# A change to a kernel

A Trainium2 kernel in raw Bass. Each change is traced through the code before it is run; then its result is given, and at the end why.

## The inputs

From the reference program:

~~~python
kernel_name = 'mk_prb_d2_jaxref_r8_1ff470'
~~~

The reference program's inputs, by name, type and shape:

~~~text
L0_attn_x: float32 [32, 256, 128]
L0_attn_Wq: float32 [128, 128]
L0_attn_bq: float32 [128]
L0_attn_Wk: float32 [128, 128]
L0_attn_bk: float32 [128]
L0_attn_Wv: float32 [128, 128]
L0_attn_bv: float32 [128]
L0_attn_Wo: float32 [128, 128]
L0_attn_bo: float32 [128]
L0_attn_g: float32 [16]
L0_attn_Wg1: float32 [64, 128]
L0_attn_bg1: float32 [64]
L0_attn_Wg2: float32 [16, 64]
L0_attn_bg2: float32 [16]
L0_ffn_Wr1: float32 [128, 32]
L0_ffn_br1: float32 [32]
L0_ffn_Wr2: float32 [32, 8]
L0_ffn_br2: float32 [8]
L0_ffn_Ws1: float32 [128, 512]
L0_ffn_bs1: float32 [512]
L0_ffn_Ws2: float32 [512, 128]
L0_ffn_bs2: float32 [128]
L0_ffn_We1: float32 [8, 128, 512]
L0_ffn_be1: float32 [8, 512]
L0_ffn_We2: float32 [8, 512, 128]
L0_ffn_be2: float32 [8, 128]
L1_attn_A_re: float32 [128, 64]
L1_attn_A_im: float32 [128, 64]
L1_attn_log_dt: float32 [128]
L1_attn_C_re: float32 [128, 64]
L1_attn_C_im: float32 [128, 64]
L1_attn_D: float32 [128]
L1_attn_W_out: float32 [128, 256]
L1_attn_b_out: float32 [256]
L1_attn_gamma: float32 [128]
L1_attn_beta: float32 [128]
L1_ffn_attn_nw: float32 [128]
L1_ffn_attn_nb: float32 [128]
L1_ffn_wg: float32 [128, 8]
L1_ffn_inter_w: float32 [8, 128, 512]
L1_ffn_inter_b: float32 [8, 512]
L1_ffn_output_w: float32 [8, 512, 128]
L1_ffn_output_b: float32 [8, 128]
L1_ffn_res_inter_w: float32 [128, 512]
L1_ffn_res_inter_b: float32 [512]
L1_ffn_res_output_w: float32 [512, 128]
L1_ffn_res_output_b: float32 [128]
L1_ffn_res_coef: float32 [128, 2]
~~~

## The kernel

This version passes the check below. Parts that the changes do not touch are left out, as marked.

~~~python
from contextlib import ExitStack, contextmanager
import numpy as np
import concourse.bass as bass
from concourse import mybir
F32 = mybir.dt.float32
F16 = mybir.dt.float16
ALU = mybir.AluOpType
ACT = mybir.ActivationFunctionType
AX = mybir.AxisListType
P = 128
B, T, D = 32, 256, 128
TOKENS = B * T
TILES = TOKENS // P
H, DK = 16, 8
HG = 64
E = 8
EA = E + 1
INTER = 512
KI = INTER // P
# ... lines 20 to 22 left out
GROUP = 4
GROUPS = TILES // GROUP
GN = GROUP * P
# ... lines 26 to 28 left out
LOW = 16
# ... lines 30 to 33 left out
LOT = 256
LOTS = (2 * TOKENS // LOT + E, TOKENS // LOT)
UNROLL = 4
# ... lines 37 to 39 left out
P_DOWN = INTER
P_BIAS = P_DOWN + KI * D
P_OUT = P_BIAS + KI
PACK = P_OUT + D
# ... lines 44 to 59 left out
    def __init__(self, engine, sem, first=0):
        self.engine, self.sem, self.first, self.n = engine, sem, first, 0
# ... lines 62 to 94 left out
def build(nc, a, out):
    with ExitStack() as ctx:
        def sb(name, shape, dt=F32):
            return ctx.enter_context(nc.sbuf_tensor(name, shape, dt))
        ps = ctx.enter_context(nc.psum_tensor("ps", [P, 8, 512], F32))
# ... lines 100 to 130 left out
        m["packs"] = sb("packs", [P, E, PACK])
# ... lines 132 to 135 left out
        with ExitStack() as layer:
            m["toeplitz"] = layer.enter_context(nc.sbuf_tensor("toeplitz", [P, LEAD, CH, T], F32))
            shared0_and_gate1(nc, a, m)
            middle(nc, a, m, out)
def first(nc, a, m, out):
    ps, cst, stream, xT, ident = m["ps"], m["cst"], m["stream"], m["xT"], m["ident"]
# ... lines 142 to 149 left out
    PRODUCT_BANK = (7, 5, 6, 7)
    LOADS = 8
    COUNTS = (1, 2)
    with ExitStack() as ctx:
# ... lines 154 to 172 left out
        hidden = sb("hidden", [HG + R1 + 1, 2, GN])
# ... lines 174 to 186 left out
        before = spare[:, n:2 * n].rearrange("p (e t) -> p e t", e=E)
# ... lines 188 to 191 left out
        sem, block = ctx.enter_context(stage(nc, "k_",
            ("s4_loaded", "cst_loaded", "rows_loaded", "w_loaded", "dt", "args", "expo", "sine", "pair", "pick",
                "dcol", "turned_pair", "copied", "product", "product_out", "zeroed", "cleaned", "blank", "chain",
                "ones", "power", "moments", "rstd", "xn_ready", "turned", "xT_ready", "hidden_ready", "relu_ready",
                "gelu_done", "logits", "routed", "weighed", "gate", "gated", "mask", "counts") + tuple(f"x{i}" for i in range(LOADS))))
# ... lines 197 to 201 left out
        def store_kernel(sp):
            sp.wait_ge(sem["product_out"], ROUNDS)
            for h in range(8):
                own = slice(LOW * h, LOW * h + LOW)
                sp.dma_start(m["kernel_dram"][h::8, 0:T].rearrange("g (i j) -> i g j", j=LOW),
                                 product[own, :, own]).then_inc(m["kernel_stored"], 16)
        @block.sync
        def _(sp):
            sp.dma_start(s4[:, :], a["s4"]).then_inc(sem["s4_loaded"], 16)
            for i in range(LOADS):
                some = slice(i * per_load, (i + 1) * per_load)
# ... lines 213 to 226 left out
        def _(pool):
# ... lines 228 to 236 left out
            pool.memset(hidden[HG + R1:HG + R1 + 1, :, :], 1.0).then_inc(sem["ones"], 1)
# ... lines 238 to 248 left out
        def _(act):
# ... lines 250 to 276 left out
            def take_xT(g):
                act.wait_ge(sem["turned"], g + 1)
                act.copy(xT[:, columns(g)], ps[:, g % 2, :]).then_inc(sem["xT_ready"], 1)
            def activate(g):
                u = g % 2
                act.wait_ge(sem["hidden_ready"], g + 1)
# ... lines 283 to 300 left out
            act.wait_ge(sem["routed"], 1)
# ... lines 302 to 304 left out
            act.wait_ge(sem["routed"], 2)
# ... lines 306 to 309 left out
        def _(dve):
            c = Chain(dve, sem["chain"])
            tt, ts, stt = dve.tensor_tensor, dve.tensor_scalar, dve.scalar_tensor_tensor
# ... lines 313 to 317 left out
            dve.tensor_copy(dcol[:, :, LOW - 1], skip.broadcast_to([P, 8])).then_inc(sem["dcol"], 1)
# ... lines 319 to 322 left out
            ts(decay[:, 1, :], are, dt1[:, :], float(LOW), ALU.mult, ALU.mult).then_inc(sem["args"], 1)
# ... lines 324 to 332 left out
            ts(phase[:, :, :], phase[:, :, :], edge, -edge, ALU.min, ALU.max).then_inc(sem["args"], 1)
# ... lines 334 to 379 left out
            def measure(g):
# ... lines 381 to 390 left out
                ts(rstd[:, u, :], mv[:, u, :, 1], EPS, None, ALU.add).then_inc(sem["moments"], 1)
# ... lines 392 to 398 left out
            def choose_first():
                c.link(dve.tensor_reduce(v[0][:, :], logits, AX.X, ALU.max))
                tt(z[:, :, :], logits, wide(v[0][:, :]), ALU.subtract).then_inc(sem["routed"], 1)
            def choose_two():
# ... lines 403 to 411 left out
                tt(v[2][:, :], v[1][:, :], v[0][:, :], ALU.subtract).then_inc(sem["routed"], 1)
# ... lines 413 to 435 left out
            def weigh_two():
                dve.wait_ge(sem["weighed"], 2)
                c.link(ts(v[3][:, :], v[2][:, :], 1.0, None, ALU.add))
# ... lines 439 to 442 left out
            wide = lambda t: t.unsqueeze(2).broadcast_to([P, TILES, E])
# ... lines 444 to 459 left out
            c.did(ts(m["gate"][:, :], m["gate"][:, :], gs[:, :], None, ALU.mult))
# ... lines 461 to 463 left out
        def _(pe):
# ... lines 465 to 474 left out
            def multiply(r):
# ... lines 476 to 478 left out
                for k in range(4):
                    g = 4 * r + k
                    bank = ps[:, PRODUCT_BANK[r], P * k:P * k + P]
                    lo, hi = (pairT[:, part, 8 * g:8 * g + 8, :].rearrange("p h i -> p (h i)") for part in range(2))
                    pe.matmul(bank, hi, lo, start=True, stop=False)
                    ins = pe.matmul(bank, pick[:, g, :, :].rearrange("p h i -> p (h i)"),
                                    dcol[:, :, :].rearrange("p h j -> p (h j)"), start=False, stop=True)
                ins.then_inc(sem["product"], 1)
            def turn(g):
# ... lines 488 to 492 left out
                ins.then_inc(sem["turned"], 1)
            def make_hidden(g):
# ... lines 495 to 498 left out
                pe.matmul(ps[0:HG + R1, 2 + u, :], w[:, :], xT[:, columns(g)], start=True, stop=True)\
                  .then_inc(sem["hidden_ready"], 1)
            def make_logits(g):
                u = g % 2
                pe.wait_ge(sem["relu_ready"], g + 1)
                for k in range(GROUP):
                    n = E * (g * GROUP + k)
                    ins = pe.matmul(ps[:, 4, n:n + E], hidden[HG:HG + R1 + 1, u, P * k:P * k + P],
# ... lines 507 to 529 left out
def first_of(c, dve, mask, value, best, tmp, jrev):
    wide = lambda t: t.unsqueeze(2).broadcast_to([P, TILES, E])
# ... lines 532 to 536 left out
def softmax_parts(c, dve, act_done, args_ready, logits, top, z, total):
    wide = lambda t: t.unsqueeze(2).broadcast_to(list(z.shape))
# ... lines 539 to 544 left out
def attention(nc, a, m):
    ps, stream, xT, ident, ident16 = m["ps"], m["stream"], m["xT"], m["ident"], m["ident16"]
    QUADS = H // 4
    OUT0, IN, PV, OUT1 = 4, 5, 6, 7
    with ExitStack() as ctx:
# ... lines 550 to 565 left out
        sem, block = ctx.enter_context(stage(nc, "a_",
            ("loaded", "v_zero", "v_ready", "qk_projected", "qk_ready", "v_projected", "v_taken", "squared", "summed",
                "seeds", "seeded", "newton", "rooted", "normal", "highs", "stacked", "q_turned", "k_turned", "q_taken", "k_taken", "scores",
                "probs", "pv", "oT_ready", "out_turned", "rsum", "on_ready", "on_turned", "onT_ready", "mixed", "added",
                "scattered")))
# ... lines 571 to 575 left out
        def _(sp):
            sp.dma_start(wqkv[:, :], a["wqkv"]).then_inc(sem["loaded"], 16)
            sp.dma_start(wo[:, :], a["wo"]).then_inc(sem["loaded"], 16)
            sp.dma_start(m["packs"][:, :, :], a["experts0"][:, 0:E, :]).then_inc(m["packs_loaded"], 16)
            sp.dma_start(m["pack0"][:, :], a["experts0"][:, E, :]).then_inc(m["pack0_loaded"], 16)
        @block.tensor
        def _(pe):
            def project_qk(b):
                if has(b - 3):
                    pe.wait_ge(sem["v_taken"], b - 2)
                elif b:
# ... lines 587 to 599 left out
            def turn_stack(which):
                bank = ps[:, IN, :].bitcast(F16)
                for g in range(4):
                    for t in range(2):
                        ins = pe.transpose(bank[:, g * T + t * P:g * T + t * P + P],
# ... lines 605 to 646 left out
            def turn_out(b):
                pe.wait_ge(sem["oT_ready"], 2 * b + 2)
                if b:
                    pe.wait_ge(sem["added"], b)
# ... lines 651 to 699 left out
            pe.wait_ge(sem["loaded"], 32)
# ... lines 701 to 725 left out
        def _(pool):
# ... lines 727 to 736 left out
            def scatter(b, n):
                pool.wait_ge(sem["probs"], b * PAIRS + 2 * n + 1)
                scatter_tile(pool, m, 0, 2 * b + n // 2, n % 2).then_inc(sem["scattered"], 16)
# ... lines 740 to 751 left out
            pool.wait_ge(sem["scattered"], 16 * 2 * TILES)
        @block.vector
        def _(dve):
# ... lines 755 to 761 left out
            def take_qk(b):
                dve.wait_ge(sem["qk_projected"], b + 1)
                wide = rows[:, R_BQKV:R_BQKV + 2 * D].unsqueeze(1).broadcast_to([P, 2, 2 * D])
                dve.tensor_tensor(qk[:, b % 2, :, :], ps[:, IN, :].rearrange("p (t n) -> p t n", t=2), wide, ALU.add)\
                   .then_inc(sem["qk_ready"], 1)
            def take_v(b):
# ... lines 768 to 770 left out
                wide = rows[:, R_BQKV + 2 * D:R_BQKV + 3 * D].rearrange("p (h d) -> p h d", d=DK)\
                    .unsqueeze(1).broadcast_to([P, 2, H, DK])
# ... lines 773 to 775 left out
            def squares(b):
# ... lines 777 to 779 left out
                dve.tensor_reduce(rn[:, b % 2, :], sq[:, :, :].rearrange("p t (h d) -> p (t h) d", d=DK),
                                  AX.X, ALU.add).then_inc(sem["summed"], 1)
            def seed(b):
                dve.wait_ge(sem["summed"], b + 1)
                first_guess(Chain(dve, sem["seeds"], b * SEED_STEPS), rn[:, b % 2, :], guess[:, :], root[:, b % 2, :])
                dve.engine_nop().then_inc(sem["seeded"], 1)
            def unit(b):
                dve.wait_ge(sem["rooted"], b + 1)
                dve.tensor_tensor(sq[:, :, :].rearrange("p t (h d) -> p (t h) d", d=DK),
                                  qk[:, b % 2, :, :].rearrange("p t (h d) -> p (t h) d", d=DK),
                                  root[:, b % 2, :].unsqueeze(2).broadcast_to([P, 4 * H, DK]),
                                  ALU.mult).then_inc(sem["normal"], 1)
            def halves():
                for which in range(2):
                    high = (slice(0, 4, 2), slice(0, 4, 3))[which]
                    low = (slice(1, 4, 2), slice(1, 3))[which]
                    for t in range(2):
                        wide = sq[:, t, D * which:D * which + D].rearrange("p (h d) -> p h d", d=DK)\
                            .unsqueeze(2).broadcast_to([P, H, 2, DK])
                        yield stack[which][:, t * H:t * H + H, :, :], high, low, wide
            def cut_high(b):
                dve.wait_ge(sem["normal"], b + 1)
# ... lines 802 to 806 left out
            def cut_low(b):
                dve.wait_ge(sem["highs"], b + 1)
                for s, high, low, wide in halves():
                    ins = dve.tensor_tensor(s[:, :, low, :], wide, s[:, :, 0:1, :].broadcast_to([P, H, 2, DK]),
# ... lines 811 to 817 left out
            def normalise(b):
                dve.wait_ge(sem["out_turned"], b + 1)
                o = [ps[:, bank, :].rearrange("p (h e) -> p h e", e=VW) for bank in (OUT0, OUT1)]
# ... lines 821 to 824 left out
                for t in range(2):
                    ins = dve.tensor_tensor(on[:, t, :].rearrange("p (h d) -> p h d", d=DK), o[t][:, :, 0:DK],
                                            rsum[:, t, :].unsqueeze(2).broadcast_to([P, H, DK]), ALU.mult)
# ... lines 828 to 832 left out
            def add(b):
                dve.wait_ge(sem["mixed"], b + 1)
                s = stream[:, 2 * b:2 * b + 2, :]
                dve.tensor_tensor(s, s, ps[:, OUT1, 0:T].rearrange("p (t d) -> p t d", d=D), ALU.add)\
                   .then_inc(sem["added"], 1)
# ... lines 838 to 872 left out
    pe.matmul(m["ps"][:, banks[1], :], ones[:, :], flat, start=True, stop=True).then_inc(sem["counts"], 1)
# ... lines 874 to 876 left out
        ins = dve.tensor_tensor_scan(before[:, e, :], ones[:, 0:TILES], totals[:, e, :], 0.0, ALU.mult, ALU.add)
# ... lines 878 to 886 left out
def grouped(nc, a, m, layer):
    ps, ident = m["ps"], m["ident"]
# ... lines 889 to 891 left out
    with ExitStack() as ctx:
        def sb(name, shape, dt=F32):
            return ctx.enter_context(nc.sbuf_tensor(f"{name}_{layer}", shape, dt))
        packs = m["packs"]
        own = sb("own", [P, UNROLL, PACK])
# ... lines 897 to 899 left out
        hidden = sb("slot_h", [P, 2, KI, LOT])
# ... lines 901 to 904 left out
        sem, block = ctx.enter_context(stage(nc, f"r{layer}_",
            ["loaded", "own_ready", "turned", "x_ready", "upped", "hidden_ready", "downed",
                "first_ready", "picked", "weight_ready", "biased", "y_ready", "y_seen", "y_free",
# ... lines 908 to 911 left out
        def _(sp):
            sp.dma_start(nwb[:, :], a["nwb"]).then_inc(sem["loaded"], 16)
            with sp.Fori(0, lots // UNROLL) as i:
                for j in range(UNROLL):
                    sp.wait_ge(sem["downed"], i * UNROLL + j + 1)
# ... lines 917 to 923 left out
        def _(dve):
            def get_own(t, j):
                dve.wait_ge(sem["downed"], t + 1)
                e = dve.value_load(m["table_int"][0:1, bass.ds(t, 1)], min_val=0, max_val=E - 1)
                dve.tensor_copy(own[:, j, :], packs[:, bass.ds(e, 1), :].rearrange("p e n -> p (e n)"))\
# ... lines 929 to 941 left out
            def take_x(t, j):
                dve.wait_ge(sem["turned"], t + 1)
# ... lines 944 to 949 left out
                ins.then_inc(sem["x_ready"], 1)
            def put_y(t, j):
                dve.wait_ge(sem["weight_ready"], t + UNROLL + 1)
                dve.wait_ge(sem["downed"], t + UNROLL + 1)
                dve.tensor_tensor(y[:, j, :, :], ps[:, 6 + j % 2, 0:HALVES * D].rearrange("p (h d) -> p h d", d=D),
                                  own[:, j, P_OUT:PACK].unsqueeze(1).broadcast_to([P, HALVES, D]),
# ... lines 956 to 959 left out
                ins.then_inc(sem["y_ready"], 1)
            dve.sem_inc(sem["x_ready"], 2)
            dve.sem_inc(sem["y_ready"], 2)
            dve.sem_inc(sem["weight_ready"], UNROLL)
            dve.wait_ge(sem["loaded"], 16)
# ... lines 965 to 967 left out
        def _(pool):
            pool.sem_inc(sem["y_free"], UNROLL)
            def send(t, j):
                pool.wait_ge(sem["y_ready"], t + 3)
# ... lines 972 to 982 left out
        def _(pe):
            pe.sem_inc(sem["downed"], UNROLL)
            pe.sem_inc(sem["upped"], 4)
            def turn(t, j):
                pe.wait_ge(sem[f"rows{j}"], rows_loaded(t, j))
                pe.wait_ge(sem["x_ready"], t + 1)
                for h in range(HALVES):
                    ins = pe.transpose(ps[:, 4 + j % 2, P * h:P * h + P], rows[:, j, h, 0:D], ident)
                ins.then_inc(sem["turned"], 1)
            def make_hidden(t, j):
                pe.wait_ge(sem["x_ready"], t + 3)
                pe.wait_ge(sem["own_ready"], t + 1)
                pe.wait_ge(sem["hidden_ready"], t + 1)
                for k in range(KI):
                    ins = pe.matmul(ps[:, 2 * (j % 2) + k // 2, (k % 2) * LOT:(k % 2) * LOT + LOT],
                                    own[:, j, P * k:P * k + P], xs[:, j % 2, :], start=True, stop=True)
                    if k % 2 == 1:
                        ins.then_inc(sem["upped"], 1)
            def make_out(t, j):
                pe.wait_ge(sem["hidden_ready"], t + 3)
                pe.wait_ge(sem["y_ready"], t + 1)
                for h in range(HALVES):
                    for k in range(KI):
                        n = INTER + D * k
                        ins = pe.matmul(ps[:, 6 + j % 2, P * h:P * h + P], hidden[:, j % 2, k, P * h:P * h + P],
                                        own[:, j, n:n + D], start=(k == 0), stop=(k == KI - 1))
                ins.then_inc(sem["downed"], 1)
            staggered(pe, [(turn, 0), (make_hidden, 1), (make_out, 2)], lots, UNROLL)
            pe.wait_ge(m["pack0_loaded"], 16)
            for g in range(2):
                for k in range(KI):
# ... lines 1014 to 1018 left out
        def _(act):
            act.sem_inc(sem["hidden_ready"], 2)
            def activate(t, j):
                act.wait_ge(sem["downed"], t + UNROLL - 1)
                for k in range(KI):
                    if k % 2 == 0:
                        act.wait_ge(sem["upped"], t * 2 + (k // 2 + 5))
                    ins = act.activation(hidden[:, j % 2, k, :],
                                         ps[:, 2 * (j % 2) + k // 2, (k % 2) * LOT:(k % 2) * LOT + LOT],
                                         act_func, bias=own[:, j, P_BIAS + k:P_BIAS + k + 1])
                ins.then_inc(sem["hidden_ready"], 1)
            staggered(act, [(activate, 0)], lots, UNROLL)
            act.wait_ge(m["pack0_loaded"], 16)
            for g in range(2):
                for k in range(KI):
                    act.wait_ge(sem["lead_upped"], g * KI + k + 1)
                    act.activation(m["h"][:, g, k, :], ps[:, k, :], ACT.Silu,
                                   bias=m["pack0"][:, P_BIAS + k:P_BIAS + k + 1]).then_inc(sem["lead_hidden"], 1)
def shared0_and_gate1(nc, a, m):
    ps, stream, xT, ident, z = m["ps"], m["stream"], m["xT"], m["ident"], m["xn"]
    pack = m["pack0"]
    BUFFERS = 2
    EARLY = 12
    with ExitStack() as ctx:
# ... lines 1043 to 1045 left out
        hidden = m["h"]
        result = sb("result", [P, GROUP, D])
        routed = sb("routed", [P, BUFFERS, 2, GROUP, D])
# ... lines 1049 to 1053 left out
        sem, block = ctx.enter_context(stage(nc, "e0_",
            ("loaded", "upped", "hidden_ready", "downed", "bias_ready", "summed", "chain", "consumed",
                "raised", "roots", "xn_ready", "z_ready", "turned", "aT_ready", "logits", "kept")
            + tuple(f"routed{u}" for u in range(BUFFERS))))
# ... lines 1058 to 1061 left out
        def _(sp):
            sp.dma_start(wg[:, :], a["wg"]).then_inc(sem["loaded"], 16)
            sp.dma_start(nwb[:, :], a["nwb"]).then_inc(sem["loaded"], 16)
            for g in range(GROUPS):
                if g >= BUFFERS:
                    sp.wait_ge(sem["consumed"], g - BUFFERS + 1)
                for c in range(2):
                    sp.dma_start(routed[:, g % BUFFERS, c, :, :], y[c][:, tiles(g), :])\
                      .then_inc(sem[f"routed{g % BUFFERS}"], 16)
# ... lines 1071 to 1073 left out
        def _(pool):
            def shift(g):
                pool.wait_ge(sem["kept"], g + 1)
                some = stream[:, tiles(g), :]
                pool.tensor_tensor(some, some, m["rows"][:, R_BETA:R_BETA + D].unsqueeze(1)
                                   .broadcast_to([P, GROUP, D]), ALU.add)
# ... lines 1080 to 1090 left out
        def _(pe):
            def make_hidden(g, ks):
                for k in ks:
                    if g:
                        pe.wait_ge(sem["hidden_ready"], (g - 1) * KI + k + 1)
                    pe.matmul(ps[:, k, :], pack[:, P * k:P * k + P], xT[:, columns(g)],
                              start=True, stop=True).then_inc(sem["upped"], 1)
            def make_out(g):
                pe.wait_ge(sem["hidden_ready"], (g + 1) * KI)
                if g:
                    pe.wait_ge(sem["summed"], g)
                for t in range(GROUP):
                    for k in range(KI):
                        n = P_DOWN + D * k
                        ins = pe.matmul(ps[:, 4, P * t:P * t + P], hidden[:, g % 2, k, P * t:P * t + P],
                                        pack[:, n:n + D], start=(k == 0), stop=(k == KI - 1))
                ins.then_inc(sem["downed"], 1)
            def turn(g):
# ... lines 1109 to 1112 left out
                    ins = pe.transpose(ps[:, 6, P * k:P * k + P], z[:, g * GROUP + k, :], ident)
                ins.then_inc(sem["turned"], 1)
            def make_logits(g):
                pe.wait_ge(sem["aT_ready"], g + 1)
                bank, g0 = (7, 0) if g < EARLY else (5, EARLY)
                for k in range(GROUP):
                    n = (E + 2) * ((g - g0) * GROUP + k)
                    first = g * GN + P * k
# ... lines 1121 to 1127 stand in the diff
                if g >= 2:
# ... lines 1129 to 1134 stand in the diff
                    make_out(g)
        @block.scalar
        def _(act):
            def activate(g, ks):
                if g >= 2 and 0 in ks:
                    act.wait_ge(sem["downed"], g - 1)
                for k in ks:
                    act.wait_ge(sem["upped"], g * KI + k + 1)
                    act.activation(hidden[:, g % 2, k, :], ps[:, k, :], ACT.Silu,
                                   bias=pack[:, P_BIAS + k:P_BIAS + k + 1]).then_inc(sem["hidden_ready"], 1)
            def normalise_again(g):
                act.wait_ge(sem["xn_ready"], g + 1)
                u = g % 2
                for k in range(GROUP):
                    ins = act.activation(z[:, g * GROUP + k, :], xn[:, u, k, :], ACT.Identity,
                                         bias=m["zero"][:, 0:1], scale=roots[:, u, 1, k:k + 1])
                ins.then_inc(sem["z_ready"], 1)
            def take_aT(g):
                act.wait_ge(sem["turned"], g + 1)
# ... lines 1154 to 1163 stand in the diff
                    activate(g + 1, range(2, KI))
                if 1 <= g <= GROUPS:
                    normalise_again(g - 1)
        @block.vector
        def _(dve):
            c = Chain(dve, sem["chain"])
            tt, ts = dve.tensor_tensor, dve.tensor_scalar
            def add_routed(g):
                r = routed[:, g % BUFFERS]
                dve.wait_ge(sem[f"routed{g % BUFFERS}"], 32 * (g // BUFFERS + 1))
                c.link(tt(r[:, 0], r[:, 0], r[:, 1], ALU.add))
                tt(stream[:, tiles(g), :], stream[:, tiles(g), :], r[:, 0], ALU.add).then_inc(sem["consumed"], 1)
            def normalise(g):
# ... lines 1177 to 1180 left out
                for k in range(GROUP):
                    ins = ts(xn[:, u, k, :], stream[:, g * GROUP + k, :], mv[:, u, k, 0:1],
# ... lines 1183 to 1187 left out
            def take_logits(bank, first, end):
                dve.wait_ge(sem["logits"], end)
                dve.tensor_copy(m["weights"][:, first * GROUP:end * GROUP, 0:E + 2],
                                ps[:, bank, 0:(end - first) * GROUP * (E + 2)].rearrange("p (k e) -> p k e", e=E + 2))
            def add_and_measure(g):
                u = g % 2
                dve.wait_ge(sem["downed"], g + 1)
                tt(result[:, :, :], ps[:, 4, :].rearrange("p (k d) -> p k d", d=D),
                   out_bias[:, :].unsqueeze(1).broadcast_to([P, GROUP, D]), ALU.add).then_inc(sem["summed"], 1)
                dve.wait_ge(sem["summed"], g + 1)
# ... lines 1198 to 1206 left out
                raised, own = spread[:, u, 0, :], spread[:, u, 1, :]
                c.link(ts(raised, mv[:, u, :, 1], EPS, None, ALU.add))
                c.link(dve.reciprocal(own, raised))
                c.link(tt(own, own, mv[:, u, :, 1], ALU.mult))
                ts(own, own, EPS_NW, None, ALU.add).then_inc(sem["raised"], 1)
            dve.wait_ge(m["pack0_loaded"], 16)
            tt(out_bias[:, :], pack[:, P_OUT:PACK], m["rows"][:, R_BO:R_BO + D], ALU.add)\
# ... lines 1214 to 1227 left out
        ins = dve.bn_stats(stats[:, k, :], tile_of(source, first + k))
# ... lines 1229 to 1232 left out
        ins = dve.bn_aggr(mv[:, k, :], stats[:, k, :])
# ... lines 1234 to 1248 left out
def middle(nc, a, m, out):
    ps, stream, xT, ident, rows, cst = m["ps"], m["stream"], m["xT"], m["ident"], m["rows"], m["cst"]
    weights, z0, toeplitz, pack = m["weights"], m["xn"], m["toeplitz"], m["pack0"]
    y = m["y"].rearrange("p (t h) -> p t h", h=D)
    CHUNKS, QUADS = D // CH, CH // 4
    SHARED_OUT = 3
    CONV, TURNED = (4, 5), (6, 7)
    GLU_TURN, GLU = (4, 7), (5, 6)
# ... lines 1257 to 1262 stand in the diff
        def sb(name, shape, dt=F32):
            return ctx.enter_context(nc.sbuf_tensor(name, shape, dt))
        hidden = m["h"]
        result = sb("result1", [P, GROUP, D])
        xc = sb("xc", [P, 2, CH, 2, B])
        yb = sb("yb", [P, 2, QUADS, T])
        w_out = sb("w_out", [P, 2 * D])
        nwb = sb("nwb1", [P, 2])
# ... lines 1271 to 1281 left out
        before = m["y"][:, 2048:2560].rearrange("p (e t) -> p e t", e=E)
# ... lines 1283 to 1287 left out
        n = ROW_BUFFERS * GROUP * ROW
        xs = xT[:, n:n + 2 * GN].rearrange("p (u n) -> p u n", u=2)
        n += 2 * GN
        routed = xT[:, n:n + SENDS * GN].rearrange("p (u k d) -> p u k d", u=SENDS, d=D)
        where = sb("where1", [P, SENDS, GROUP], mybir.dt.int32)
        share = sb("share1", [P, SENDS, GROUP])
        slots = m["slot_dram"][1][0:TOKENS, :].rearrange("(g p k) d -> g p (k d)", p=P, k=GROUP)
        final = out[0:TOKENS, :].rearrange("(t p) d -> p t d", p=P)
# ... lines 1296 to 1306 stand in the diff
            sp.dma_start(pack[:, :], a["experts1"][:, E, :]).then_inc(sem["loaded"], 16)
            sp.dma_start(w_out[:, :], a["w_out"]).then_inc(sem["loaded"], 16)
            sp.dma_start(nwb[:, :], a["nwb"]).then_inc(sem["loaded"], 16)
            for q in range(LEAD, CHUNKS):
                sp.wait_ge(sem["convolved"], q - LEAD + 1)
                load_toeplitz(sp, m, q)
            def store(g):
                sp.wait_ge(sem["added"], g + 1)
                sp.dma_start(final[:, tiles(g), :], stream[:, tiles(g), :]).then_inc(sem["stored"], 16)
            def load_rows(r):
                if r >= ROW_BUFFERS:
                    sp.wait_ge(sem["x_ready"], r - ROW_BUFFERS + 1)
                sp.dma_start(rows1[:, r % ROW_BUFFERS, :, :].rearrange("p k d -> p (k d)"), slots[r, :, :])\
                  .then_inc(sem[f"rows{r % ROW_BUFFERS}"], 16)
            def load_pack(e):
                sp.dma_start(m["packs"][:, e, :], a["experts1"][:, e, :]).then_inc(sem[f"pack{e}"], 16)
            for g in range(GROUPS - 6):
                store(g)
            sp.wait_ge(sem["scattered"], 16 * TILES)
            sp.wait_ge(sem["upped"], GROUPS // 2 * KI)
# ... lines 1327 to 1339 left out
            sp.wait_ge(sem["stored"], 16 * GROUPS)
        @block.gpsimd
        def _(pool):
            def take_chunk(q):
                if q >= 2:
                    pool.wait_ge(sem["convolved"], q - 1)
                for t in range(2):
                    ins = pool.tensor_tensor(
                        xc[:, q % 2, :, t, :], z0[:, t::2, q * CH:q * CH + CH].rearrange("p b c -> p c b"),
                        m["ratio"][:, t::2].unsqueeze(1).broadcast_to([P, CH, B]), ALU.mult)
                ins.then_inc(sem["xc_ready"], 1)
            def scatter(first, n):
                pool.wait_ge(sem["slots"], 1)
                for t in range(first, first + n):
                    scatter_tile(pool, m, 1, t, 0).then_inc(sem["scattered"], 16)
# ... lines 1355 to 1359 left out
            def add(g):
                pool.wait_ge(sem["scaled"], g + 1)
                pool.wait_ge(sem["evicted"], g + 1)
                some = stream[:, tiles(g), :]
                pool.tensor_tensor(some, some, z[:, g % 3, :, :], ALU.add).then_inc(sem["added"], 1)
# ... lines 1365 to 1374 left out
                if g >= 3:
                    add(g - 3)
                if done < TILES:
                    scatter(done, 3)
                    done += 3
                    if done + 3 > TILES:
                        scatter(done, TILES - done)
                        done = TILES
# ... lines 1383 to 1390 stand in the diff
            for j in range(SENDS):
                pool.wait_ge(sem[f"sent{j}"], 16 * GROUP * len(range(j, GROUPS, SENDS)))
        @block.tensor
        def _(pe):
            def convolve(q):
                pe.wait_ge(m[f"toeplitz{q % LEAD}"], 16 * (q // LEAD + 1))
                pe.wait_ge(sem["xc_ready"], q + 1)
                if q >= 2:
                    pe.wait_ge(sem["yb_ready"], q - 1)
                for k in range(QUADS):
                    bank = ps[:, CONV[q % 2], k * T:k * T + T]
                    for r in range(4):
                        pe.matmul(bank[32 * r:32 * r + 32, :], xc[:, q % 2, 4 * k + r, 0, :],
                                  toeplitz[:, q % LEAD, 4 * k + r, :], start=True, stop=False,
                                  tile_position=(0, 32 * r), skip_group_check=True)
                    for r in range(4):
                        ins = pe.matmul(bank[32 * r:32 * r + 32, 0:P], xc[:, q % 2, 4 * k + r, 1, :],
                                        toeplitz[:, q % LEAD, 4 * k + r, P:T], start=False, stop=True,
                                        tile_position=(0, 32 * r), skip_group_check=True)
                ins.then_inc(sem["convolved"], 1)
            def turn(q):
                pe.wait_ge(sem["yb_ready"], q + 1)
                if q < 2:
                    pe.wait_ge(sem["slots"], 1)
                else:
                    pe.wait_ge(sem["placed"], q - 1)
# ... lines 1417 to 1421 left out
                ins.then_inc(sem["turned"], 1)
            def make_hidden(g):
                r = g - GROUPS
                if g == 0:
                    pe.wait_ge(sem["loaded"], 48)
                if r >= 0:
                    pe.wait_ge(sem["x_ready"], r + 1)
                    pe.wait_ge(sem[f"pack{r // PER}"], 16)
                    own, x = m["packs"][:, r // PER, :], xs[:, r % 2, :]
                else:
                    own, x = pack, xT[:, g * GN:g * GN + GN]
                for k in range(KI):
                    n = g * KI + k
                    if n >= 3:
                        pe.wait_ge(sem["hidden_ready"], n - 2)
# ... lines 1437 to 1443 stand in the diff
                for t in range(GROUP):
# ... lines 1445 to 1452 stand in the diff
                    pe.wait_ge(sem["biased"], GROUPS)
                else:
                    pe.wait_ge(sem["x_ready"], r - 1)
                for k in range(GROUP):
                    ins = pe.transpose(ps[:, ROW_TURN[r % 2], P * k:P * k + P],
                                       rows1[:, r % ROW_BUFFERS, k, 0:D], ident)
                ins.then_inc(sem["rows_turned"], 1)
            def half(i):
# ... lines 1461 to 1473 stand in the diff
                if g >= 2:
                    pe.wait_ge(sem["yT_ready"], g - 1)
                for k in range(GROUP):
                    ins = pe.transpose(ps[:, GLU_TURN[g % 2], P * k:P * k + P], y[:, g * GROUP + k, :], ident)
                ins.then_inc(sem["y_turned"], 1)
            def project(g):
                pe.wait_ge(sem["yT_ready"], g + 1)
                if g:
# ... lines 1482 to 1509 left out
            for i in range(done, 2 * ALL):
                half(i)
        @block.scalar
        def _(act):
            def take_chunk(q):
                act.wait_ge(sem["convolved"], q + 1)
                if q >= 2:
                    act.wait_ge(sem["turned"], q - 1)
                act.copy(yb[:, q % 2, :, :], ps[:, CONV[q % 2], :].rearrange("p (j t) -> p j t", t=T)[:, :, ::-1])\
                   .then_inc(sem["yb_ready"], 1)
            def activate(g):
                own = m["packs"][:, (g - GROUPS) // PER, :] if g >= GROUPS else pack
                if g >= 2:
                    act.wait_ge(sem["downed"], g - 1)
                for k in range(KI):
                    n = g * KI + k
                    act.wait_ge(sem["upped"], n + 1)
                    act.activation(hidden[:, g % 2, k, :], ps[:, n % 3, :], ACT.Gelu_apprx_tanh,
                                   bias=own[:, P_BIAS + k:P_BIAS + k + 1]).then_inc(sem["hidden_ready"], 1)
            def half(i):
                if i == 0:
                    activate(0)
                elif i % 2 and i < 2 * ALL - 1:
                    activate((i + 1) // 2)
            def take_yT(g):
# ... lines 1535 to 1537 left out
                else:
                    act.wait_ge(sem["convolved"], CHUNKS)
# ... lines 1540 to 1545 left out
            def normalise(g):
                u = g % 3
                act.wait_ge(sem["offset"], g + 1)
                if g >= 3:
                    act.wait_ge(sem["added"], g - 2)
# ... lines 1551 to 1553 left out
                ins.then_inc(sem["normal"], 1)
# ... lines 1555 to 1558 left out
            act.wait_ge(sem["loaded"], 48)
# ... lines 1560 to 1584 left out
            for i in range(done + 1, 2 * ALL):
                half(i)
        @block.vector
        def _(dve):
            c = Chain(dve, sem["chain"])
            tt, ts, stt = dve.tensor_tensor, dve.tensor_scalar, dve.scalar_tensor_tensor
            wide = lambda t: t.unsqueeze(2).broadcast_to([P, TILES, E])
            def choose():
                jrev = cst[:, C_JREV:C_JREV + E].unsqueeze(1).broadcast_to([P, TILES, E])
# ... lines 1594 to 1599 left out
                c.did(ts(rowbuf[:, :, ROW_E1], v[1], -1.0, float(E), ALU.mult, ALU.add))
                c.did(ts(rowbuf[:, :, ROW_ID], token, float(TOKENS), None, ALU.add))
# ... lines 1602 to 1607 left out
                c.link(ts(v[3], v[2], float(CAP), None, ALU.is_lt))
# ... lines 1609 to 1615 left out
                c.link(ts(place, place, float(CAP), None, ALU.is_lt))
# ... lines 1617 to 1621 left out
            def put_chunk(q):
                dve.wait_ge(sem["turned"], q + 1)
# ... lines 1624 to 1627 left out
                ins.then_inc(sem["placed"], 1)
            def evict(g):
                dve.wait_ge(sem["downed"], g + 1)
                if g:
                    dve.wait_ge(sem["evicted"], g)
                tt(result[:, :, :], ps[:, SHARED_OUT, :].rearrange("p (k d) -> p k d", d=D),
                   pack[:, P_OUT:PACK].unsqueeze(1).broadcast_to([P, GROUP, D]), ALU.add).then_inc(sem["summed"], 1)
                dve.wait_ge(sem["summed"], g + 1)
# ... lines 1636 to 1643 left out
            def take_rows(r):
                dve.wait_ge(sem["rows_turned"], r + 1)
                if r >= 2:
                    dve.wait_ge(sem["upped"], (GROUPS + r - 1) * KI)
                if r >= SENDS:
                    dve.wait_ge(sem[f"sent{r % SENDS}"], 16 * GROUP * (r // SENDS))
                some = rows1[:, r % ROW_BUFFERS, :, :]
                area = float(BLANK * P * (r // 2 % SPARE))
                dve.tensor_copy(share[:, r % SENDS, :], some[:, :, ROW_DW])
                c.link(stt(place1[:, :], some[:, :, ROW_W2], -area, some[:, :, ROW_ID], ALU.mult, ALU.add))
                ts(where[:, r % SENDS, :], place1[:, :], -float(TOKENS), None, ALU.add)
# ... lines 1655 to 1670 stand in the diff
                    dve.wait_ge(sem["normal"], g - 2)
                tt(glu[:, g % 3, :, :], ps[:, GLU[0]:GLU[0] + 2, :].rearrange("p k (j d) -> p (k j) d", d=2 * D),
                   rows[:, R_BOUT:R_BOUT + 2 * D].unsqueeze(1).broadcast_to([P, GROUP, 2 * D]), ALU.add)\
                    .then_inc(sem["biased"], 1)
            def gate_and_measure(g):
                u = g % 3
                dve.wait_ge(sem["tanh"], g + 1)
                value = glu[:, u, :, 0:D]
# ... lines 1679 to 1687 left out
                ts(rstd[:, u, :], mv[:, u, :, 1], 4 * EPS, None, ALU.add).then_inc(sem["raised"], 1)
# ... lines 1689 to 1693 left out
            def scale(g):
                dve.wait_ge(sem["normal"], g + 1)
                tt(z[:, g % 3, :, :], z[:, g % 3, :, :],
                   rows[:, R_GAMMA:R_GAMMA + D].unsqueeze(1).broadcast_to([P, GROUP, D]), ALU.mult)\
                    .then_inc(sem["scaled"], 1)
            c.did(dve.memset(zeros[:, :], 0.0))
            choose()
            dve.wait_ge(sem["loaded"], 48)
# ... lines 1702 to 1748 left out
def arrange(i):
# ... lines 1750 to 1753 left out
    def pack(up, shared_up, down, shared_down, bias, shared_bias, out, shared_out):
        up = np.concatenate([up, shared_up[None]]).transpose(1, 0, 2)
        down = np.concatenate([down, shared_down[None]]).reshape(EA, KI, P, D).transpose(2, 0, 1, 3)
        bias = np.concatenate([bias, shared_bias[None]]).reshape(EA, KI, P).transpose(2, 0, 1)
        out = np.broadcast_to(np.concatenate([out, shared_out[None]])[None], (P, EA, D))
        return np.concatenate([up, down.reshape(P, EA, KI * D), bias, out], axis=2)
    r = {
        "x": f("L0_attn_x").reshape(TOKENS, D),
        "cst": constants(),
        "rows": np.broadcast_to(np.concatenate([
# ... lines 1764 to 1774 left out
        "experts0": pack(*(f("L0_ffn_" + n) for n in ("We1", "Ws1", "We2", "Ws2", "be1", "bs1", "be2", "bs2"))),
# ... lines 1776 to 1778 left out
        "experts1": pack(*(f("L1_ffn_" + n) for n in ("inter_w", "res_inter_w", "output_w", "res_output_w",
# ... lines 1780 to 1793 left out
~~~

## The check

Each version is built for the chip and then run in the instruction-level simulator with its race detector on. The run must end, and the outputs must be finite and agree with the reference within bounds. A version can fail by a data race, a semaphore race, a deadlock, NaN or inf, wrong values, a read of memory that it has not written, or a refusal by the build. The simulator fills memory that was never written with NaN and refuses most reads of bytes that still belong to an earlier tile.

## Change 1, to the kernel above

~~~diff
--- before.py
+++ after.py
@@ -1121,7 +1121,6 @@
                     ins = pe.matmul(ps[:, bank, n:n + E + 2], xT[:, first:first + P], wg[:, :], start=True, stop=True)
                 ins.then_inc(sem["logits"], 1)
             pe.sem_inc(sem["upped"], 2 * KI)
-            pe.wait_ge(sem["loaded"], 32)
             for g in range(GROUPS + 2):
                 if 2 <= g + 1 < GROUPS:
                     make_hidden(g + 1, range(0, 2))
@@ -1129,6 +1128,8 @@
                     turn(g - 2)
                 if 2 <= g + 1 < GROUPS:
                     make_hidden(g + 1, range(2, KI))
+                if g == 2:
+                    pe.wait_ge(sem["loaded"], 32)
                 if g >= 2:
                     make_logits(g - 2)
                 if g < GROUPS:
@@ -1154,10 +1155,11 @@
                 act.activation(xT[:, columns(g)], ps[:, 6, :], ACT.Identity, bias=nwb[:, 1:2],
                                scale=nwb[:, 0:1]).then_inc(sem["aT_ready"], 1)
             act.sem_inc(sem["hidden_ready"], 2 * KI)
-            act.wait_ge(sem["loaded"], 32)
             for g in range(GROUPS + 2):
                 if 2 <= g + 1 < GROUPS:
                     activate(g + 1, range(0, 2))
+                if g == 2:
+                    act.wait_ge(sem["loaded"], 32)
                 if g >= 2:
                     take_aT(g - 2)
                 if 2 <= g + 1 < GROUPS:
@@ -1257,6 +1259,7 @@
     COUNTS = (6, 7)
     ROW_TURN = (4, 5)
     ROW_BUFFERS, SENDS = 3, 6
+    TILE_OUT = (3, 6, 7)
     ALL = 2 * GROUPS
     PER = GROUPS // E
     with ExitStack() as ctx:
@@ -1296,11 +1299,11 @@
         sem, block = ctx.enter_context(stage(nc, "m_",
             tuple(f"rows{j}" for j in range(ROW_BUFFERS)) + tuple(f"sent{j}" for j in range(SENDS)) +
             tuple(f"pack{e}" for e in range(E)) +
-            ("stored", "rows_turned", "x_ready", "y_biased", "y_ready", "loaded", "xc_ready", "convolved", "yb_ready", "turned", "placed",
+            ("stored", "rows_turned", "x_ready", "loaded", "xc_ready", "convolved", "yb_ready", "turned", "placed",
                 "upped", "hidden_ready", "downed", "summed", "evicted",
                 "args", "expo", "mask", "counts", "chain", "slots", "zeros",
                 "y_turned", "yT_ready", "projected", "biased", "tanh", "gated", "stats", "raised", "rstd", "offset",
-                "normal", "scaled", "added", "scattered")))
+                "normal", "scaled", "added", "scattered", "tile_downed", "tile_summed", "tile_ready")))
         tiles = lambda g: slice(g * GROUP, g * GROUP + GROUP)
         @block.sync
         def _(sp):
@@ -1383,8 +1386,8 @@
             pool.wait_ge(sem["scattered"], 16 * TILES)
             pool.wait_ge(sem["stored"], 16 * GROUPS)
             for r in range(GROUPS):
-                pool.wait_ge(sem["y_ready"], r + 1)
-                for k in range(GROUP):
+                for k in range(GROUP):
+                    pool.wait_ge(sem["tile_ready"], r * GROUP + k + 1)
                     pool.indirect_dma_start(
                         out, bass.IndirectOffsetOnAxis(ap=where[:, r % SENDS, k:k + 1], axis=0),
                         routed[:, r % SENDS, k, :], None, compute_op=ALU.add).then_inc(sem[f"sent{r % SENDS}"], 16)
@@ -1437,7 +1440,6 @@
                     pe.matmul(ps[:, n % 3, :], own[:, P * k:P * k + P], x,
                               start=True, stop=True).then_inc(sem["upped"], 1)
             def make_out(g):
-                own = m["packs"][:, (g - GROUPS) // PER, :] if g >= GROUPS else pack
                 pe.wait_ge(sem["hidden_ready"], (g + 1) * KI)
                 if g:
                     pe.wait_ge(sem["summed"], g)
@@ -1445,8 +1447,24 @@
                     for k in range(KI):
                         n = P_DOWN + D * k
                         ins = pe.matmul(ps[:, SHARED_OUT, P * t:P * t + P], hidden[:, g % 2, k, P * t:P * t + P],
-                                        own[:, n:n + D], start=(k == 0), stop=(k == KI - 1))
+                                        pack[:, n:n + D], start=(k == 0), stop=(k == KI - 1))
                 ins.then_inc(sem["downed"], 1)
+            def make_tiles(r):
+                g = GROUPS + r
+                own = m["packs"][:, r // PER, :]
+                pe.wait_ge(sem["hidden_ready"], (g + 1) * KI)
+                if r == 0:
+                    pe.wait_ge(sem["summed"], GROUPS)
+                for t in range(GROUP):
+                    i = r * GROUP + t
+                    if i >= len(TILE_OUT):
+                        pe.wait_ge(sem["tile_summed"], i - len(TILE_OUT) + 1)
+                    bank = ps[:, TILE_OUT[i % len(TILE_OUT)], 0:P]
+                    for k in range(KI):
+                        n = P_DOWN + D * k
+                        ins = pe.matmul(bank, hidden[:, g % 2, k, P * t:P * t + P], own[:, n:n + D],
+                                        start=(k == 0), stop=(k == KI - 1))
+                    ins.then_inc(sem["tile_downed"], 1)
             def turn_rows(r):
                 pe.wait_ge(sem[f"rows{r % ROW_BUFFERS}"], 16 * (r // ROW_BUFFERS + 1))
                 if r < 2:
@@ -1461,13 +1479,15 @@
                 if i == 0:
                     make_hidden(0)
                 elif i == 2 * ALL - 1:
-                    make_out(ALL - 1)
+                    make_tiles(GROUPS - 1)
                 elif i % 2:
                     make_hidden((i + 1) // 2)
                     if GROUPS <= (i + 1) // 2 + 1 < ALL:
                         turn_rows((i + 1) // 2 + 1 - GROUPS)
+                elif i // 2 - 1 < GROUPS:
+                    make_out(i // 2 - 1)
                 else:
-                    make_out(i // 2 - 1)
+                    make_tiles(i // 2 - 1 - GROUPS)
             def turn_y(g):
                 if g == 0:
                     pe.wait_ge(sem["placed"], CHUNKS)
@@ -1655,16 +1675,14 @@
                 ts(xs[:, r % 2, :], ps[:, ROW_TURN[r % 2], :], nwb[:, 0:1], nwb[:, 1:2], ALU.mult, ALU.add)\
                     .then_inc(sem["x_ready"], 1)
             def put_y(r):
-                dve.wait_ge(sem["downed"], GROUPS + r + 1)
-                some = routed[:, r % SENDS, :, :]
-                tt(some, ps[:, SHARED_OUT, :].rearrange("p (k d) -> p k d", d=D),
-                   m["packs"][:, r // PER, P_OUT:PACK].unsqueeze(1).broadcast_to([P, GROUP, D]), ALU.add)\
-                    .then_inc(sem["summed"], 1)
-                dve.wait_ge(sem["summed"], GROUPS + r + 1)
-                for k in range(GROUP):
-                    ins = ts(routed[:, r % SENDS, k, :], routed[:, r % SENDS, k, :],
-                             share[:, r % SENDS, k:k + 1], None, ALU.mult)
-                ins.then_inc(sem["y_ready"], 1)
+                own = m["packs"][:, r // PER, P_OUT:PACK]
+                for k in range(GROUP):
+                    i = r * GROUP + k
+                    some = routed[:, r % SENDS, k, :]
+                    dve.wait_ge(sem["tile_downed"], i + 1)
+                    tt(some, ps[:, TILE_OUT[i % len(TILE_OUT)], 0:P], own, ALU.add).then_inc(sem["tile_summed"], 1)
+                    dve.wait_ge(sem["tile_summed"], i + 1)
+                    ts(some, some, share[:, r % SENDS, k:k + 1], None, ALU.mult).then_inc(sem["tile_ready"], 1)
             def add_bias(g):
                 dve.wait_ge(sem["projected"], g + 1)
                 if g >= 3:
~~~

### Trace

1. Hunks in order.
 - Hunks 1 and 2 (shared0_and_gate1, PE): `pe.wait_ge(sem["loaded"], 32)` moves from before the loop to trip g == 2, ahead of `make_logits(g - 2)`.
 - Hunk 3 (ACT): the same wait moves to g == 2, ahead of `take_aT(g - 2)`.
 - Hunk 4 (middle): adds `TILE_OUT = (3, 6, 7)`, PSUM banks.
 - Hunk 5: drops `y_biased` and `y_ready`, adds `tile_downed`, `tile_summed`, `tile_ready`.
 - Hunk 6 (Pool): the indirect send waits per tile on `tile_ready`.
 - Hunk 7 (PE): `make_out` uses `pack` only; new `make_tiles(r)` writes banks 3, 6, 7 and increments `tile_downed`.
 - Hunk 8 (PE `half`): `make_out` for indices below GROUPS, `make_tiles` from there on.
 - Hunk 9 (DVE): `put_y` goes per tile, on `tile_downed`, `tile_summed`, `tile_ready`.

2. Constants: TOKENS = 8192, TILES = 64, GROUPS = 16, ALL = 32, KI = 4, PER = 2, SENDS = 6. The ACT side of `middle` (`activate`, `half`) appears in no hunk, so its printed lines stand.

3. Moved `loaded` waits. The bytes are `wg` and `nwb`, written by two DMAs of 16 each, so 32 is the full count. Does anything on PE read `wg` before g == 2? Only `make_logits` does among the printed lines, and its first call is `make_logits(0)` at g == 2, directly after the wait. `make_hidden`, `turn` and `make_out` read `pack`, `xT`, `z` and `hidden`. On ACT, `nwb` is read in `take_aT`, first called at g == 2 after the wait; `activate` and `normalise_again` read `pack`, `xn` and `roots`. The wait precedes each first use.

4. Banks 6 and 7 in `make_tiles`. Bank 6 was GLU output (`GLU = (5, 6)`), read by DVE in `add_bias`; bank 7 was `GLU_TURN[1]`, read by ACT before `yT_ready`. When does PE first write them? `make_tiles(0)` runs at i = 34 (34 // 2 - 1 = 16). PE earlier runs `turn_rows(0)` at i = 29, since (29 + 1) // 2 + 1 = 16, and that contains `pe.wait_ge(sem["biased"], GROUPS)`. All sixteen `add_bias` reads are then finished. `project(15)` must have run for `biased` to reach 16, and it waits `pe.wait_ge(sem["yT_ready"], g + 1)`, so the bank 7 reads are finished as well. Bank 3 was last read by `evict(15)`, and `make_tiles(0)` waits `summed` >= 16, which that read increments. No conflict on entry to the three banks.

5. Reuse within the tile rotation. Tile i = 3 uses bank 3 again and waits `tile_summed` >= 1, attached to the DVE add that reads tile 0. Tile i = 4 on bank 6 waits for 2. Tile i = 63 uses bank TILE_OUT[0] = 3 and waits for 61, that is tile 60, which also used bank 3. Each `[P, 128]` fp32 output lies in one bank, and each group begins with `start=(k == 0)`. The rotation is ordered by its own waits.

6. `put_y` and the send. The add writes `some`, increments `tile_summed`, and the multiply first waits `tile_summed` >= i + 1, which covers the same-engine read-after-write. `tile_ready` is attached to the multiply, and Pool waits r * GROUP + k + 1. Each send still increments `sent{j}` by 16, four per r, as `take_rows` counts with `16 * GROUP * (r // SENDS)`. The semaphore counts agree here.

7. Waits that depended on what was removed. The old `make_out` ran for g = 0..31 and raised `downed` to 32; now it runs for g = 0..15, and `make_tiles` raises only `tile_downed`. Which waits on `downed` remain? `evict(g)` asks for g + 1. ACT `activate(g)` still says `if g >= 2: act.wait_ge(sem["downed"], g - 1)`, and its `half` calls `activate((i + 1) // 2)` for odd i up to 61, so g reaches 31, needing `downed` >= 30. Is there another increment? The printed increments of `downed` in this stage come from `make_out` alone. The old `put_y` waited on `GROUPS + r + 1` as the completion count of `make_out`, which agrees with one increment per call.

8. Running it by hand.
 - `make_out(15)` at i = 32: `downed` becomes 16.
 - `make_hidden(17)` at i = 33: `activate(17)` waits `downed` >= 16, passes, and `hidden_ready` ends at 18 * 4 = 72.
 - i = 34: `make_tiles(0)` waits `hidden_ready` >= 68 and `summed` >= 16, and can write tiles 0 to 3 with `put_y(0)` freeing bank 3; `tile_downed` becomes 4.
 - i = 35: PE starts `make_hidden(18)`. ACT starts `activate(18)` and waits `downed` >= 17.
 
 Nothing can raise `downed` to 17, since `half` never calls `make_out` above 15.

9. Consequence on the other engines. In `make_hidden(18)`, n = 72..75 with the wait `hidden_ready` >= n - 2: 70, 71, 72 pass, and n = 75 needs 73, which only `activate(18)` could give. PE stops there. `make_tiles(1)` at i = 36 is never issued, so `tile_downed` stays at 4. `put_y(1)` needs 5 and Pool needs `tile_ready` >= 5, so both stop. Even had PE gone on, ACT's wait has no source. The exact interleaving of DVE calls is in left-out lines, but it cannot help: `downed` is a PE increment.

10. The same removal affects `summed`: `make_out` waits `summed` >= g for g up to 15, and `make_tiles(0)` waits 16, which `evict` supplies. No starvation there. The added `tile_*` names are registered in the stage list, and no printed line still uses `y_ready`.

11. Weighing. The moved loads and the new bank rotation close on their printed waits. The `downed` wait in ACT's `activate(18)` asks for 17 while the total is 16, on every schedule. No earlier fault was found that would be met first. The forecast is a hang: ACT waits for ever, then PE, DVE and Pool behind it.

Verdict before the run: it deadlocks (chance of passing: 3 in 100).

### Result

The version deadlocked.

~~~text
DeadlockException: Deadlock detected!
simulate(): machine quiescent with 9 timeline(s) still parked — deadlock:
  The program has branches, so an instruction said to be still to come may never run.
  Core 0: ACT is stuck at I-13980 (EventSemaphore, just before kernel.py:1547): m_downed (Sem136) is 16 and must be >= 17. Everything found on this core that adds to it has run; PE I-13024 (Matmult, kernel.py:1449) is the last in program order.
  Core 0: PL is stuck at I-11769 (RegisterMove, just before kernel.py:1391): m_tile_ready (Sem162) is 4 and must be >= 5. DVE I-14789 (TensorScalarPtr, kernel.py:1685) would add 1, but comes 6 instructions after I-14780, where DVE is stuck; 59 more instructions would add to it.
  Core 0: SP is stuck at I-11383 (DMACopy, kernel.py:1322): m_x_ready (Sem127) is 3 and must be >= 4. DVE I-14785 (TensorScalarPtr, kernel.py:1675) would add 1, but comes 4 instructions after I-14780, where DVE is stuck; 12 more instructions would add to it.
  Core 0: DVE is stuck at I-14780 (EventSemaphore, just before kernel.py:1672): m_rows_turned (Sem126) is 3 and must be >= 4. PE I-13075 (Matmult, kernel.py:1475) would add 1, but comes 5 instructions after I-13069, where PE is stuck; 12 more instructions would add to it.
  Core 0: PE is stuck at I-13069 (Matmult, kernel.py:1440): m_hidden_ready (Sem135) is 72 and must be >= 73. ACT I-13981 (Activation, kernel.py:1547) would add 1, but comes 1 instruction after I-13980, where ACT is stuck; 55 more instructions would add to it.
~~~

## Trying a fix

Steps 7 and 8 found this fault: ACT's `m_downed` is 16 and must be >= 17 in `activate(18)`; the other four waits stand behind it. From g = 18 on, the wait can count `make_tiles(g - 2 - GROUPS)`, the last reader of `hidden[:, g % 2]`, through `tile_downed`.

~~~diff
--- before.py
+++ after.py
@@ -1540,5 +1540,7 @@
             def activate(g):
                 own = m["packs"][:, (g - GROUPS) // PER, :] if g >= GROUPS else pack
-                if g >= 2:
+                if g >= GROUPS + 2:
+                    act.wait_ge(sem["tile_downed"], (g - 1 - GROUPS) * GROUP)
+                elif g >= 2:
                     act.wait_ge(sem["downed"], g - 1)
                 for k in range(KI):
~~~

`activate(18)` now asks for 4, which `make_tiles(0)` supplied before the stop, and `activate(31)` asks for 56 of 64. Each count stands on the last matmul that reads the hidden half about to be overwritten. The remaining risk is the left-out DVE order: `make_tiles(r)` needs `put_y(r)` to free a bank midway. The message puts `take_rows(3)` after `put_y(0)`, and `turn_rows(3)` precedes `make_tiles(1)`, so no cycle is expected. A race in the later, so far unexecuted rounds stays possible. Chance of passing: 90 in 100.

The patched version passed the check.

The run confirms the cause: with the wait moved to `tile_downed`, every round ends and the outputs agree; on a chip the patched version was not run. The patch cures the fault and adds no more order than overwriting a half of `hidden` needs. It gives up no part of the change. The moved `loaded` waits and the bank rotation passed only together with the rest.

## Why change 1 failed

The deciding rule is that a wait above the total of all increments on its semaphore never ends, whatever the schedule; it comes from the code and the message. Before the change `make_out` served all 32 groups, so its `downed` total covered ACT's last call and guarded each half of `hidden`. The Trainium skill's page "Debugging Trainium Hangs" names unsatisfiable semaphore waits as a hang cause, so a chip would hang too (not run).

The trace in hindsight. The verdict was right, and steps 7 and 8 decided it. Step 9 is false in "`put_y(1)` needs 5 and Pool needs `tile_ready` >= 5, so both stop": Pool stops there, but DVE stops earlier, on `rows_turned`. Step 10 is false read literally in "no printed line still uses `y_ready`": `grouped` uses its own semaphore of that name, though none in `middle` does. Step 1 miscounts the hunks: the diff has ten, its "Hunk 7" joins the seventh and eighth, and its "Hunk 8" and "Hunk 9" are the ninth and tenth; nothing rests on this. Step 4's account of bank 7 leans partly on the left-out body of `take_yT`. The pass of the patched version settles the moved `loaded` waits and the bank rotation for the simulator only.

To carry over. When a change takes increments away from a semaphore, as when some calls of a producer raise a new one instead, check each wait left on the old semaphore, on every engine, against its new final total.
